# A change to a kernel

A Trainium2 kernel in Tile for eight cores. Each change is traced through the code before it is run; then its result is given, and at the end why.

## The inputs

From the reference program:

~~~python
kernel_name = 'mk_seq_preln_d1_jaxref_r4_ef20d3'
~~~

The reference program's inputs, by name, type and shape, before any split over the cores:

~~~text
L0_attn_x: bfloat16 [8, 1024, 256]
L0_attn_in_proj_w: bfloat16 [1024, 256]
L0_attn_conv_w: bfloat16 [512, 1, 4]
L0_attn_x_proj_w: bfloat16 [96, 512]
L0_attn_dt_proj_w: bfloat16 [512, 64]
L0_attn_dt_proj_b: bfloat16 [512]
L0_attn_A_log: bfloat16 [512, 16]
L0_attn_D: bfloat16 [512]
L0_attn_out_proj_w: bfloat16 [256, 512]
L0_ffn_Ws1: bfloat16 [256, 128]
L0_ffn_Ws2: bfloat16 [128, 256]
L0_ffn_W1: bfloat16 [8, 256, 128]
L0_ffn_W2: bfloat16 [8, 128, 256]
L0_ffn_Wr: bfloat16 [256, 8]
~~~

## The kernel

This version passes the check below.

~~~python
import concourse.bass as bass
from concourse import mybir
from concourse.libnrt import PhysicalAddress, get_dma_mask_from_physical, logical_to_physical_core_id
from concourse.masks import make_identity
BF = mybir.dt.bfloat16
F32 = mybir.dt.float32
AF = mybir.ActivationFunctionType
OP = mybir.AluOpType
CHUNKS = [256, 512, 256]
L, DM, ED, NS, R, K, NE, FF = 1024, 256, 512, 16, 64, 4, 8, 128
NI = ED // 128
GROUPS = [list(range(8))]
def input_shard_spec():
    return {"L0_attn_x": (("core_a", "core_b", "hbm"), None, None)}
def kernel(tc, ins, outs):
    nc = tc.nc
    out = outs[0]
    PS = bass.MemoryType.PSUM
    with (
        tc.tile_pool(name="const", bufs=1) as cp,
        tc.tile_pool(name="pre", bufs=2) as pp,
        tc.tile_pool(name="scan", bufs=4) as sp,
        tc.tile_pool(name="post", bufs=2) as qp,
        tc.tile_pool(name="dram", bufs=2, space=bass.MemoryType.DRAM) as dp,
        tc.tile_pool(name="psb", bufs=2, space=PS) as psb,
        tc.tile_pool(name="psy", bufs=1, space=PS) as psy,
        tc.tile_pool(name="psw", bufs=3, space=PS) as psw,
    ):
        x = ins["L0_attn_x"]
        xs = cp.tile([128, 8, DM], BF, name="xs")
        def load_x(c):
            nc.sync.dma_start(
                out=xs[:, 2 * c : 2 * c + 2, :],
                in_=x[0, 256 * c : 256 * c + 256, :].rearrange("(j p) d -> p j d", p=128),
            )
        win = cp.tile([128, 2, NI, DM], BF, name="win")
        wsrc = ins["L0_attn_in_proj_w"].rearrange("(h p i) d -> p h i d", h=2, p=128)
        convw = cp.tile([128, NI, K], BF, name="convw")
        xw = cp.tile([96, ED], BF, name="xw")
        dtw = cp.tile([128, NI, R], BF, name="dtw")
        alog = cp.tile([128, NI, NS], BF, name="alog")
        dtb_b = cp.tile([128, NI], BF, name="dtb_b")
        dsk = cp.tile([128, NI], BF, name="dsk")
        wo = cp.tile([128, 2, ED], BF, name="wo")
        w1 = cp.tile([128, 2, NE + 1, FF], BF, name="w1")
        w2 = cp.tile([128, NE + 1, DM], BF, name="w2")
        wr = cp.tile([128, 2, NE], BF, name="wr")
        ident = cp.tile([128, 128], BF, name="ident")
        mhalf = cp.tile([128, 1], F32, name="mhalf")
        sel = cp.tile([NE, NE, 128], BF, name="sel")
        wk = cp.tile([128, 2, K, NI, 128], BF, name="wk")
        wz = cp.tile([128, 2, NI, 128], BF, name="wz")
        xwT = cp.tile([128, NI, 96], BF, name="xwT")
        dtwT = cp.tile([R, NI, 128], BF, name="dtwT")
        aneg = cp.tile([128, NI, NS], F32, name="aneg")
        dtb = cp.tile([128, NI], F32, name="dtb")
        diagD = cp.tile([128, NI, 128], BF, name="diagD")
        xnT = cp.tile([128, 2, 3 + L], BF, name="xnT")
        hlast = cp.tile([128, NI, NS], BF, name="hlast")
        woT = cp.tile([128, NI, DM], BF, name="woT")
        def ln_stats(src, NT, pool, tag):
            st = pool.tile([128, NT, nc.vector.BN_STATS_DIM], F32, name="st" + tag)
            mv = pool.tile([128, NT, 2], F32, name="mv" + tag)
            for j in range(NT):
                nc.vector.bn_stats(st[:, j, :], src[:, j, :])
                nc.vector.bn_aggr(mv[:, j, :], st[:, j, :])
            rs = pool.tile([128, NT], F32, name="rs" + tag)
            nc.vector.tensor_scalar_add(rs[:], mv[:, :, 1], 1.0e-5)
            nc.gpsimd.tensor_tensor(out=rs[:], in0=rs[:], in1=mhalf[:].to_broadcast([128, NT]), op=OP.pow)
            return mv, rs
        def ln_apply(src, NT, dst, mv, rs):
            for j in range(NT):
                nc.vector.tensor_scalar(
                    out=dst[:, j, :], in0=src[:, j, :], scalar1=mv[:, j, 0:1], scalar2=rs[:, j : j + 1],
                    op0=OP.subtract, op1=OP.mult,
                )
        def norm_transpose(xn, NT):
            ps = psw.tile([128, 2, NT * 128], BF, name="w")
            for a in range(2):
                for j in range(NT):
                    nc.tensor.transpose(ps[:, a, j * 128 : j * 128 + 128], xn[:, j, a * 128 : a * 128 + 128], ident[:])
            return ps
        def diag_vector(dst, src, n):
            nc.vector.tensor_tensor(
                out=dst, in0=ident[:].unsqueeze(1).to_broadcast([128, n, 128]),
                in1=src.unsqueeze(2).to_broadcast([128, n, 128]), op=OP.mult,
            )
        def diag_pool(dst, src, n):
            nc.gpsimd.affine_select(
                dst, src.unsqueeze(2).to_broadcast([128, n, 128]),
                pattern=[[0, n], [1, 128]], compare_op=OP.is_equal, fill=0.0, base=0, channel_multiplier=-1,
            )
        def silu2(dst, ps):
            th = pp.tile([128, ps.shape[1]], F32, name="th")
            nc.scalar.activation(th[:], ps[:], AF.Tanh, scale=0.5)
            nc.vector.scalar_tensor_tensor(out=dst, in0=th[:], scalar=1.0, in1=ps[:], op0=OP.add, op1=OP.mult)
        def conv(s, i):
            t0, T = s["t0"], s["T"]
            ps = psw.tile([128, T], F32, name="w")
            for q in range(2 * K):
                a, k = q // K, q % K
                nc.tensor.matmul(
                    ps[:], lhsT=wk[:, a, k, i, :], rhs=xnT[:, a, t0 + k : t0 + k + T],
                    start=(q == 0), stop=(q == 2 * K - 1),
                )
            return ps
        def zproj(s, i):
            t0, T = s["t0"], s["T"]
            ps = psw.tile([128, T], F32, name="w")
            for a in range(2):
                nc.tensor.matmul(ps[:], lhsT=wz[:, a, i, :], rhs=xnT[:, a, 3 + t0 : 3 + t0 + T], start=(a == 0), stop=(a == 1))
            return ps
        def xproj(s):
            T, NT, xc = s["T"], s["NT"], s["xc"]
            pd = psw.tile([96, T], F32, name="w")
            for i in range(NI):
                nc.tensor.matmul(pd[:], lhsT=xwT[:, i, :], rhs=xc[:, i, :], start=(i == 0), stop=(i == NI - 1))
            pb = psw.tile([128, NT, NS], F32, name="w")
            for j in range(NT):
                for i in range(NI):
                    nc.tensor.matmul(
                        pb[:, j, :], lhsT=xc[:, i, j * 128 : j * 128 + 128], rhs=xwT[:, i, R : R + NS],
                        start=(i == 0), stop=(i == NI - 1),
                    )
            return pd, pb
        def c_rows(s, dbc):
            T = s["T"]
            cdr = dp.tile([NS, T], BF, name="cdr")
            nc.sync.dma_start(out=cdr[:], in_=dbc[80:96, :])
            cbc = s["cbc"] = pp.tile([128, NS, T], BF, name="cbc", tag=f"cbc{T}", bufs=1)
            nc.sync.dma_start(out=cbc[:], in_=cdr[:].flatten().partition_broadcast(128))
        def soft(s, i, dbc):
            pt = psw.tile([128, s["T"]], F32, name="w")
            nc.tensor.matmul(pt[:], lhsT=dtwT[:, i, :], rhs=dbc[0:R, :], start=True, stop=True)
            nc.scalar.activation(s["delta"][:, i, :], pt[:], AF.Softplus, bias=dtb[:, i : i + 1])
        def dx_transpose(s, j, dx):
            px = psw.tile([128, NI, 128], BF, name="w")
            for i in range(NI):
                nc.tensor.transpose(px[:, i, :], dx[:, i, j * 128 : j * 128 + 128], ident[:])
            return px
        def tiles(s):
            T, NT = s["T"], s["T"] // 128
            s["NT"], s["j0"] = NT, s["t0"] // 128
            s["xc"] = pp.tile([128, NI, T], BF, name="xc", tag=f"xc{T}", bufs=1)
            s["delta"] = pp.tile([128, NI, T], F32, name="delta", tag=f"delta{T}", bufs=1)
            s["diagb"] = pp.tile([128, NT, NS, 128], BF, name="diagb", tag=f"diagb{T}", bufs=1)
            s["dxT"] = pp.tile([128, NT, NI, 128], BF, name="dxT", tag=f"dxT{T}", bufs=1)
            s["a0"] = None
        def spin(n):
            t = psy.tile([128, 128], F32, name="y")
            for _ in range(n):
                nc.tensor.matmul(t[:], lhsT=ident[:], rhs=ident[:], start=True, stop=True)
        def startup(s, nxt):
            T, NT = s["T"], s["T"] // 128
            load_x(0)
            nc.scalar.dma_start(out=win[:, 0], in_=wsrc[:, 0])
            nc.sync.dma_start(out=convw[:], in_=ins["L0_attn_conv_w"].rearrange("(p i) o k -> p i (o k)", p=128))
            nc.vector.memset(mhalf[:], -0.5)
            warm = pp.tile([128, 1], F32, name="warm")
            nc.scalar.activation(warm[:], mhalf[:], AF.Exp)
            make_identity(nc, ident[:])
            spin(30)
            nc.scalar.dma_start(out=win[:, 1], in_=wsrc[:, 1])
            nc.sync.dma_start(out=xw[:], in_=ins["L0_attn_x_proj_w"][:, :])
            nc.sync.dma_start(out=dtw[:], in_=ins["L0_attn_dt_proj_w"].rearrange("(p i) r -> p i r", p=128))
            load_x(1)
            load_x(2)
            nc.vector.memset(xnT[:, :, 0:3], 0.0)
            dg = [pp.tile([128, K, 128], BF, name="dg", bufs=4) for i in range(NI)]
            st0 = ln_stats(xs[:, 0:NT, :], NT, pp, "")
            diag_vector(dg[0][:], convw[:, 0, :], K)
            diag_vector(dg[1][:], convw[:, 1, :], K)
            diag_pool(dg[2][:], convw[:, 2, :], K)
            diag_pool(dg[3][:], convw[:, 3, :], K)
            nc.gpsimd.dma_start(out=alog[:], in_=ins["L0_attn_A_log"].rearrange("(p i) n -> p i n", p=128))
            nc.gpsimd.dma_start(out=dtb_b[:], in_=ins["L0_attn_dt_proj_b"].rearrange("(p i) -> p i", p=128))
            nc.gpsimd.dma_start(out=dsk[:], in_=ins["L0_attn_D"].rearrange("(p i) -> p i", p=128))
            xn = pp.tile([128, NT, DM], BF, name="xn")
            ln_apply(xs[:, 0:NT, :], NT, xn, *st0)
            def taps(i, ps):
                for a in range(2):
                    nc.tensor.matmul(ps[a], lhsT=win[:, 0, i, a * 128 : a * 128 + 128], rhs=dg[i][:], start=True, stop=True)
            def taps_out(i, ps):
                (nc.scalar.copy if i == 0 else nc.vector.tensor_copy)(wk[:, 0, :, i, :], ps[0])
                nc.scalar.copy(wk[:, 1, :, i, :], ps[1])
            def big():
                t = psb.tile([128, 2, K, 128], F32, name="b")
                return [t[:, 0], t[:, 1]]
            pt = [big(), big()]
            taps(0, pt[0])
            taps(1, pt[1])
            taps_out(0, pt[0])
            px = norm_transpose(xn, NT)
            pt.append([psw.tile([128, K, 128], F32, name="w")[:] for _ in range(2)])
            taps(2, pt[2])
            taps_out(1, pt[1])
            nc.vector.tensor_copy(xnT[:, :, 3 : 3 + T], px[:])
            pt.append(big())
            taps(3, pt[3])
            taps_out(2, pt[2])
            taps_out(3, pt[3])
            pc = [conv(s, 0)]
            px = psw.tile([128, NI, 96], BF, name="w")
            for i in range(NI):
                nc.tensor.transpose(px[:, i, :], xw[:, i::NI], ident[0:96, 0:96])
            nc.vector.tensor_scalar_mul(xwT[:], px[:], 0.5)
            pc.append(conv(s, 1))
            silu2(s["xc"][:, 0, :], pc[0])
            px = psw.tile([R, NI, 128], BF, name="w")
            for i in range(NI):
                nc.tensor.transpose(px[:, i, :], dtw[:, i, :], ident[:])
            nc.vector.tensor_copy(dtwT[:], px[:])
            pc.append(conv(s, 2))
            silu2(s["xc"][:, 1, :], pc[1])
            pc.append(conv(s, 3))
            silu2(s["xc"][:, 2, :], pc[2])
            silu2(s["xc"][:, 3, :], pc[3])
            nc.vector.tensor_copy(dtb[:], dtb_b[:])
            pz = psb.tile([128, 2, NI, 128], F32, name="b")
            for a in range(2):
                for i in range(NI):
                    nc.tensor.matmul(pz[:, a, i, :], lhsT=win[:, 1, i, a * 128 : a * 128 + 128], rhs=ident[:], start=True, stop=True)
            pd, pb = xproj(s)
            nc.scalar.activation(aneg[:], alog[:], AF.Exp)
            dbc = pp.tile([96, T], BF, name="dbc")
            nc.vector.tensor_copy(dbc[:], pd[:])
            bt = pp.tile([128, NT, NS], BF, name="bt")
            nc.vector.tensor_copy(bt[:], pb[:])
            c_rows(s, dbc)
            for i in range(NI):
                soft(s, i, dbc)
            spin(20)
            nc.vector.tensor_scalar_mul(aneg[:], aneg[:], -1.0)
            diagb, dxT, delta = s["diagb"], s["dxT"], s["delta"]
            diag_vector(diagb[:, 1, 0:4, :], bt[:, 1, 0:4], 4)
            for n in (0, 4):
                diag_pool(diagb[:, 0, n : n + 4, :], bt[:, 0, n : n + 4], 4)
            dx = pp.tile([128, NI, T], BF, name="dx", bufs=1)
            for i in range(NI):
                nc.vector.tensor_tensor(out=dx[:, i, :], in0=delta[:, i, :], in1=s["xc"][:, i, :], op=OP.mult)
            nc.vector.memset(delta[:, :, 0:1], 1.0e30)
            for j in range(NT):
                px = dx_transpose(s, j, dx)
                nc.vector.tensor_copy(dxT[:, j], px[:])
            s["ready"] = True
            diag_vector(diagb[:, 1, 4:8, :], bt[:, 1, 4:8], 4)
            diag_pool(diagb[:, 0, 8:16, :], bt[:, 0, 8:16], 8)
            diag_pool(diagb[:, 1, 8:16, :], bt[:, 1, 8:16], 8)
            unit_decay(units[0])
            unit_input(units[0])
            for a in range(2):
                nc.scalar.copy(wz[:, a], pz[:, a])
            unit_decay(units[1])
            spin(16)
            nxt["stats"] = ln_stats(xs[:, 2:4, :], 2, pp, "")
        def rest_loads():
            load_x(3)
            nc.sync.dma_start(out=wo[:], in_=ins["L0_attn_out_proj_w"].rearrange("(a p) e -> p a e", p=128))
            w1src = ins["L0_ffn_W1"].rearrange("e (a p) f -> p a e f", p=128)
            for a in range(2):
                nc.sync.dma_start(out=w1[:, a, 0:NE, :], in_=w1src[:, a])
            nc.sync.dma_start(out=w1[:, :, NE, :], in_=ins["L0_ffn_Ws1"].rearrange("(a p) f -> p a f", p=128))
            nc.sync.dma_start(out=w2[:, 0:NE, :], in_=ins["L0_ffn_W2"].rearrange("e f d -> f e d"))
            nc.sync.dma_start(out=w2[:, NE, :], in_=ins["L0_ffn_Ws2"][:, :])
            nc.sync.dma_start(out=wr[:], in_=ins["L0_ffn_Wr"].rearrange("(a p) e -> p a e", p=128))
        def later_weights():
            ps = psw.tile([128, NI, DM], BF, name="w")
            for i in range(NI):
                for a in range(2):
                    nc.tensor.transpose(ps[:, i, a * 128 : a * 128 + 128], wo[:, a, i::NI], ident[:])
            yield
            nc.scalar.activation(woT[:], ps[:], AF.Copy, scale=0.25)
            nc.gpsimd.tensor_copy(sel[:], ident[0:NE, 0:NE].unsqueeze(2).to_broadcast([NE, NE, 128]))
            yield
        def norm1(t0, st=None):
            j0 = t0 // 128
            xn = pp.tile([128, 2, DM], BF, name="xn")
            if st is None:
                st = ln_stats(xs[:, j0 : j0 + 2, :], 2, pp, "")
                yield
            ln_apply(xs[:, j0 : j0 + 2, :], 2, xn, *st)
            yield
            ps = norm_transpose(xn, 2)
            yield
            nc.scalar.copy(xnT[:, :, 3 + t0 : 3 + t0 + 256], ps[:])
        def pre(s):
            T = s["T"]
            tiles(s)
            NT, xc, delta, dxT, diagb = s["NT"], s["xc"], s["delta"], s["dxT"], s["diagb"]
            ps = None
            for i in range(NI):
                if ps is not None:
                    silu2(xc[:, i - 1, :], ps)
                ps = conv(s, i)
                yield
            silu2(xc[:, NI - 1, :], ps)
            yield
            pd, pb = xproj(s)
            yield
            dbc = pp.tile([96, T], BF, name="dbc")
            nc.scalar.copy(dbc[:], pd[:])
            bt = pp.tile([128, NT, NS], BF, name="bt")
            nc.scalar.copy(bt[:], pb[:])
            c_rows(s, dbc)
            HN = NS // 2
            for j in range(NT):
                if j % 4 == 1:
                    btf = pp.tile([128, NS], F32, name="btf")
                    nc.vector.tensor_copy(btf[:], pb[:, j, :])
                    for n in range(NS):
                        nc.vector.tensor_scalar_mul(diagb[:, j, n, :], ident[:], btf[:, n : n + 1])
                elif j % 4 == 3:
                    btf = pp.tile([128, NS], F32, name="btf")
                    nc.vector.tensor_copy(btf[:], pb[:, j, :])
                    s["diag_act"] = (j, btf)
                else:
                    for nh in range(2):
                        n = slice(nh * HN, nh * HN + HN)
                        diag_pool(diagb[:, j, n, :], bt[:, j, n], HN)
            yield
            dx = pp.tile([128, NI, T], BF, name="dx", bufs=1)
            for i in range(NI):
                soft(s, i, dbc)
                nc.gpsimd.tensor_tensor(out=dx[:, i, :], in0=delta[:, i, :], in1=xc[:, i, :], op=OP.mult)
            dfirst = pp.tile([128, NI], F32, name="dfirst")
            nc.scalar.copy(dfirst[:], delta[:, :, 0])
            yield
            nc.gpsimd.memset(delta[:, :, 0:1], 1.0e30)
            a0 = pp.tile([128, NI, NS], F32, name="a0")
            for i in range(NI):
                nc.scalar.activation(a0[:, i, :], aneg[:, i, :], AF.Exp, scale=dfirst[:, i : i + 1])
            yield
            for j in range(0, NT, 2):
                px = [dx_transpose(s, j + q, dx) for q in range(2)]
                yield
                for q in range(2):
                    nc.scalar.copy(dxT[:, j + q], px[q][:])
                if j + 3 == NT - 1:
                    q, btf = s["diag_act"]
                    for n in range(NS):
                        nc.scalar.activation(diagb[:, q, n, :], ident[:], AF.Copy, scale=btf[:, n : n + 1])
            s["a0"] = a0
            s["ready"] = True
            yield
        def gate(s):
            T = s["T"]
            zs = s["zs"] = pp.tile([128, NI, T], BF, name="zs", tag=f"zs{T}", bufs=1)
            ps = None
            for i in range(NI + 1):
                if ps is not None:
                    silu2(zs[:, i - 1, :], ps)
                if i < NI:
                    ps = zproj(s, i)
                yield
        def unit_decay(u):
            s, i, g = u["s"], u["i"], u["g"]
            T, NG = s["T"], 1024 // s["T"]
            a = u["a"] = sp.tile([128, NG, T], F32, name="a")
            for n in range(NG):
                nc.scalar.activation(a[:, n, :], s["delta"][:, i, :], AF.Exp, scale=aneg[:, i, g * NG + n : g * NG + n + 1])
        def unit_input(u):
            s, i, g = u["s"], u["i"], u["g"]
            T, NT, NG = s["T"], s["NT"], 1024 // s["T"]
            carries = s["a0"] is not None
            if carries and g == 0:
                cy = s["cy"] = sp.tile([128, NS], BF, name="cy")
                nc.gpsimd.tensor_tensor(out=cy[:], in0=s["a0"][:, i, :], in1=hlast[:, i, :], op=OP.mult)
            b = u["b"] = psb.tile([128, NG, T], F32, name="b")
            NB = 512 // T
            for bk in range(NG // NB):
                ns = slice(bk * NB, bk * NB + NB)
                nn = slice(g * NG + bk * NB, g * NG + bk * NB + NB)
                for j in range(NT):
                    nc.tensor.matmul(
                        b[:, ns, j * 128 : j * 128 + 128], lhsT=s["dxT"][:, j, i, :], rhs=s["diagb"][:, j, nn, :],
                        start=(j == 0), stop=(j == NT - 1) and not carries, skip_group_check=True,
                    )
                if carries:
                    nc.tensor.matmul(b[:, ns, 0], lhsT=ident[:], rhs=s["cy"][:, nn], start=False, stop=True, skip_group_check=True)
        def unit_scan(u):
            s, i, g = u["s"], u["i"], u["g"]
            T, NG = s["T"], 1024 // s["T"]
            n0 = g * NG
            h = sp.tile([128, NG, T], BF, name="h", bufs=3)
            nc.vector.tensor_tensor_scan(
                out=h[:].rearrange("p n t -> p (n t)"), data0=u["a"][:].rearrange("p n t -> p (n t)"),
                data1=u["b"][:].rearrange("p n t -> p (n t)"), initial=0.0, op0=OP.mult, op1=OP.add,
            )
            hc = u["hc"] = sp.tile([128, NG, T], BF, name="hc", bufs=5)
            eng = nc.vector if u["k"] + 1 == len(units) else nc.gpsimd
            eng.tensor_tensor(out=hc[:], in0=h[:], in1=s["cbc"][:, n0 : n0 + NG, :], op=OP.mult)
            if s["c"] + 1 < nch:
                nc.gpsimd.tensor_copy(hlast[:, i, n0 : n0 + NG], h[:, :, T - 1])
        def unit_sum(u):
            s, i, g = u["s"], u["i"], u["g"]
            T, NG = s["T"], 1024 // s["T"]
            n0 = g * NG
            if g == 0:
                s["y"] = psy.tile([128, T], F32, name="y")
                nc.tensor.matmul(s["y"][:], lhsT=diagD[:, i, :], rhs=s["xc"][:, i, :], start=True, stop=False)
            y = s["y"]
            for n in range(NG):
                nc.tensor.matmul(y[:], lhsT=ident[:], rhs=u["hc"][:, n, :], start=False, stop=(n0 + n == NS - 1))
            if n0 + NG == NS:
                if i == 0:
                    s["yg"] = pp.tile([128, NI, T], BF, name="yg", tag=f"yg{T}", bufs=1)
                nc.vector.tensor_tensor(out=s["yg"][:, i, :], in0=y[:], in1=s["zs"][:, i, :], op=OP.mult)
        def mix(s, j):
            ps = psw.tile([128, DM], F32, name="w")
            nc.tensor.matmul(ps[:], lhsT=ident[:], rhs=xs[:, s["j0"] + j, :], start=True, stop=False)
            for i in range(NI):
                nc.tensor.matmul(ps[:], lhsT=s["yg"][:, i, j * 128 : j * 128 + 128], rhs=woT[:, i, :], start=False, stop=(i == NI - 1))
            return ps
        def logits(s, xT):
            NT = s["NT"]
            ps = psw.tile([128, NT, NE], F32, name="w")
            for j in range(NT):
                for a in range(2):
                    nc.tensor.matmul(ps[:, j, :], lhsT=xT[:, a, j * 128 : j * 128 + 128], rhs=wr[:, a, :], start=(a == 0), stop=(a == 1))
            return ps
        def gap(s, ps):
            NT = s["NT"]
            lg = qp.tile([128, NT, NE], F32, name="lg")
            nc.vector.tensor_copy(lg[:], ps[:])
            mx = qp.tile([128, NT, 8], F32, name="mx")
            for j in range(NT):
                nc.vector.max(mx[:, j, :], lg[:, j, :])
            pr = qp.tile([128, NT], F32, name="pr")
            nc.vector.tensor_tensor(out=pr[:], in0=mx[:, :, 1], in1=mx[:, :, 0], op=OP.subtract)
            return lg, mx, pr
        def bias(s, lg, mx, pr):
            NT = s["NT"]
            nc.scalar.activation(pr[:], pr[:], AF.Exp)
            mk = qp.tile([128, NT, NE], F32, name="mk")
            nc.vector.tensor_tensor(out=mk[:], in0=lg[:], in1=mx[:, :, 0:1].to_broadcast([128, NT, NE]), op=OP.is_ge)
            nc.vector.tensor_scalar(out=pr[:], in0=pr[:], scalar1=1.0, scalar2=1.0, op0=OP.add, op1=OP.is_le)
            nc.vector.tensor_tensor(out=mk[:], in0=mk[:], in1=pr[:].unsqueeze(2).to_broadcast([128, NT, NE]), op=OP.mult)
            mb = qp.tile([128, NT, NE], BF, name="mb")
            nc.vector.tensor_scalar(out=mb[:], in0=mk[:], scalar1=1.0, scalar2=1.0e30, op0=OP.subtract, op1=OP.mult)
            return mb
        def bias_transpose(s, mb):
            ps = psw.tile([NE, s["T"]], BF, name="w")
            for j in range(s["NT"]):
                nc.tensor.transpose(ps[:, j * 128 : j * 128 + 128], mb[:, j, :], ident[:])
            return ps
        def up(ps, m, xT):
            for a in range(2):
                nc.tensor.matmul(ps, lhsT=w1[:, a, m, :], rhs=xT[:, a, :], start=(a == 0), stop=(a == 1 and m == NE), skip_group_check=True)
        def masked(ps, m, mT):
            if m < NE:
                nc.tensor.matmul(ps, lhsT=sel[:, m, :], rhs=mT[:], start=False, stop=True, skip_group_check=True)
        def down(j, hT, ps):
            for m in ORDER:
                nc.tensor.matmul(ps[:], lhsT=hT[:, m, j * 128 : j * 128 + 128], rhs=w2[:, m, :], start=(m == ORDER[0]), stop=(m == ORDER[-1]))
        def post(s):
            T, NT = s["T"], s["NT"]
            x1 = qp.tile([128, NT, DM], F32, name="x1", bufs=1)
            ps = None
            for j in range(NT + 1):
                if ps is not None:
                    nc.scalar.copy(x1[:, j - 1, :], ps[:])
                if j < NT:
                    ps = mix(s, j)
                yield
            stt = ln_stats(x1, NT, qp, "2")
            yield
            xn = qp.tile([128, NT, DM], BF, name="xn2", bufs=1)
            ln_apply(x1, NT, xn, *stt)
            yield
            yield
            xT = qp.tile([128, 2, T], BF, name="xT", bufs=1)
            ps = norm_transpose(xn, NT)
            yield
            nc.scalar.copy(xT[:], ps[:])
            yield
            ps = logits(s, xT)
            g = gap(s, ps)
            yield
            yield
            mb = bias(s, *g)
            yield
            ps = bias_transpose(s, mb)
            yield
            mT = qp.tile([NE, T], BF, name="mT")
            nc.scalar.copy(mT[:], ps[:])
            yield
            hT = qp.tile([128, NE + 1, T], BF, name="hT", bufs=1)
            ps = None
            for q in range(len(ORDER) + 1):
                if ps is not None:
                    m = ORDER[q - 1]
                    r = qp.tile([128, T], BF, name="r")
                    nc.scalar.activation(r[:], ps[:], AF.Relu)
                    if T == 512 and m % 2:
                        nc.vector.tensor_tensor(out=hT[:, m, :], in0=r[:], in1=r[:], op=OP.mult)
                    else:
                        nc.scalar.activation(hT[:, m, :], r[:], AF.Square)
                if q < len(ORDER):
                    ps = psw.tile([128, T], F32, name="w")
                    up(ps[:], ORDER[q], xT)
                    masked(ps[:], ORDER[q], mT)
                yield
            fin = qp.tile([128, NT, DM], BF, name="fin", bufs=1)
            for j in range(NT):
                ps = psw.tile([128, DM], F32, name="w")
                down(j, hT, ps)
                nc.vector.tensor_tensor(out=fin[:, j, :], in0=ps[:], in1=x1[:, j, :], op=OP.add)
                yield
            send(s, fin)
            yield
        def last_post(s):
            T, NT = s["T"], s["NT"]
            x1 = qp.tile([128, NT, DM], F32, name="x1", bufs=1)
            ps = [mix(s, j) for j in range(NT)]
            for j in range(NT):
                nc.scalar.copy(x1[:, j, :], ps[j][:])
            stt = ln_stats(x1, NT, qp, "2")
            xn = qp.tile([128, NT, DM], BF, name="xn2", bufs=1)
            ln_apply(x1, NT, xn, *stt)
            xT = qp.tile([128, 2, T], BF, name="xT", bufs=1)
            ps = norm_transpose(xn, NT)
            nc.scalar.copy(xT[:, 0], ps[:, 0])
            nc.vector.tensor_copy(xT[:, 1], ps[:, 1])
            g = gap(s, logits(s, xT))
            pre_act = {NE: psy.tile([128, T], F32, name="y")[:]}
            big = [psb.tile([128, 4, T], F32, name="b") for _ in range(2)]
            for m in range(NE):
                pre_act[m] = big[m // 4][:, m % 4, :]
            up(pre_act[NE], NE, xT)
            def ups(lo, hi):
                for q in range(lo, hi, 2):
                    for a in range(2):
                        for m in (q, q + 1):
                            nc.tensor.matmul(
                                pre_act[m], lhsT=w1[:, a, m, :], rhs=xT[:, a, :], start=(a == 0 and m == q), stop=False, skip_group_check=True
                            )
            ups(0, 4)
            mb = bias(s, *g)
            ps = bias_transpose(s, mb)
            ups(4, NE)
            mT = qp.tile([NE, T], BF, name="mT")
            nc.vector.tensor_copy(mT[:], ps[:])
            hT = qp.tile([128, NE + 1, T], BF, name="hT", bufs=1)
            for m in ORDER:
                masked(pre_act[m], m, mT)
            for m in ORDER:
                r = qp.tile([128, T], F32, name="rl", bufs=4)
                nc.scalar.activation(r[:], pre_act[m], AF.Relu)
                nc.vector.scalar_tensor_tensor(out=hT[:, m, :], in0=pre_act[m], scalar=0.0, in1=r[:], op0=OP.max, op1=OP.mult)
            fin = qp.tile([128, NT, DM], BF, name="fin", bufs=1)
            pf = [psw.tile([128, DM], F32, name="w") for j in range(NT)]
            for m in ORDER:
                for j in range(NT):
                    nc.tensor.matmul(pf[j][:], lhsT=hT[:, m, j * 128 : j * 128 + 128], rhs=w2[:, m, :], start=(m == ORDER[0]), stop=(m == ORDER[-1]))
            for j in range(NT):
                nc.vector.tensor_tensor(out=fin[:, j, :], in0=pf[j][:], in1=x1[:, j, :], op=OP.add)
            for _ in receive(st[1]):
                pass
            send(s, fin)
        def send(s, fin):
            c, t0, T, NT = s["c"], s["t0"], s["T"], s["NT"]
            for arm in tc.SwitchCoreId([mybir.EngineType.Pool]):
                rank = arm.logical % 8
                root = arm.logical - rank
                phys = [logical_to_physical_core_id(root + q, arm.node_id_4) for q in range(8)]
                assert phys[rank] == arm.pa.phys
                if rank != 0:
                    pa = PhysicalAddress.from_phys(phys[0], node_id=arm.node_id_4)
                    cc.remote_dma(
                        every[c][rank].rearrange("(j p) d -> p j d", p=128), fin[:], remote_sem=cc.sems[c], pid=pa.pnc, routing_id=pa.rid,
                        dma_engine_mask=get_dma_mask_from_physical(phys[rank], phys[0]),
                    )
            nc.sync.dma_start(out=out[0, t0 : t0 + T, :].rearrange("(j p) d -> p j d", p=128), in_=fin[:])
        def receive(s):
            c, t0, T, NT = s["c"], s["t0"], s["T"], s["NT"]
            ev = every[c]
            for arm in tc.SwitchCoreId([mybir.EngineType.Pool, mybir.EngineType.SP]):
                rank = arm.logical % 8
                root = arm.logical - rank
                phys = [logical_to_physical_core_id(root + q, arm.node_id_4) for q in range(8)]
                if rank == 0:
                    inc = sum(get_dma_mask_from_physical(p, phys[0]).bit_count() for p in phys[1:])
                    if c == 0:
                        cc.wait_entry_barrier(synchronizes=[e[:] for e in every])
                    cc.wait_inc(cc.sems[c], inc, acquire=[ev[:]])
                    nc.sync.dma_start(out=out[1:8, t0 : t0 + T, :], in_=ev[1:8])
            yield
        LAG = 3
        ORDER = [NE] + list(range(NE))
        nch = len(CHUNKS)
        t0s = [sum(CHUNKS[:c]) for c in range(nch)]
        every = [dp.tile([8, CHUNKS[c], DM], BF, name=f"every{c}", bufs=1) for c in range(nch)]
        st = [dict(c=c, t0=t0s[c], T=CHUNKS[c]) for c in range(nch)]
        units = [
            dict(s=st[c], i=i, g=g) for c in range(nch) for i in range(NI) for g in range(NS * CHUNKS[c] // 1024)
        ]
        for k, u in enumerate(units):
            u["k"] = k
        def chain(*gens):
            for g in gens:
                yield from g
        def sub(c):
            if c == 1:
                g = norm1(t0s[1] + 256)
                h = norm1(t0s[1], st[1]["stats"])
                done = object()
                while (next(h, done), next(g, done)) != (done, done):
                    yield
            else:
                yield from norm1(t0s[c])
        def dprep():
            diag_pool(diagD[:], dsk[:], NI)
            yield
        def idle(n):
            for _ in range(n):
                yield
        work = [
            [(chain(dprep(), gate(st[0])), 2), (chain(sub(1), pre(st[1]), gate(st[1])), 1)],
            [(chain(gate(st[1]), sub(2), pre(st[2]), gate(st[2])), 1), (chain(later_weights(), idle(2), post(st[0]), idle(4), receive(st[0])), 1)],
            [(chain(idle(5), post(st[1])), 2)],
        ]
        work[0][1] = (chain(sub(1), pre(st[1])), 1)
        E = mybir.EngineType
        with tc.collective(replica_groups=GROUPS, shared_outs=[e[:] for e in every], sems=nch) as cc:
            with tc.manual_schedule(engines={E.Activation, E.PE, E.DVE, E.Pool}):
                tiles(st[0])
                startup(st[0], st[1])
            rest_loads()
            with tc.manual_schedule(engines={E.Activation, E.PE, E.Pool}):
                for k, u in enumerate(units):
                    c = u["s"]["c"]
                    for v, fn in ((k + 2, unit_decay), (k + 1, unit_input)):
                        if v < len(units):
                            assert "ready" in units[v]["s"], (k, v)
                            fn(units[v])
                    unit_scan(u)
                    if k >= LAG:
                        unit_sum(units[k - LAG])
                    for g, r in work[c]:
                        for _ in range(r + (r == 1 and k < 3)):
                            next(g, None)
                    if k + 1 == len(units) or units[k + 1]["s"]["c"] != c:
                        for g, _ in work[c]:
                            print("left", c, sum(1 for _ in g))
                for u in units[-LAG:]:
                    unit_sum(u)
                last_post(st[2])
                for _ in receive(st[2]):
                    pass
~~~

## The check

Each version is built for the chip and then run in the instruction-level simulator with its race detector on. The run must end, and the outputs must be finite and agree with the reference within bounds. A version can fail by a data race, a semaphore race, a deadlock, NaN or inf, wrong values, a read of memory that it has not written, or a refusal by the build. The simulator fills memory that was never written with NaN and refuses most reads of bytes that still belong to an earlier tile. Tile gives a tile its slot at its first write; tiles of one tag take their slots in the order in which the code first writes them, while other ready work may be reordered; a deadlock over slots is found when the kernel is built.

## Change 1, to the kernel above

~~~diff
--- before.py
+++ after.py
@@ -47,6 +47,7 @@
         wr = cp.tile([128, 2, NE], BF, name="wr")
         ident = cp.tile([128, 128], BF, name="ident")
         mhalf = cp.tile([128, 1], F32, name="mhalf")
+        eps = cp.tile([128, 1], F32, name="eps")
         sel = cp.tile([NE, NE, 128], BF, name="sel")
         wk = cp.tile([128, 2, K, NI, 128], BF, name="wk")
         wz = cp.tile([128, 2, NI, 128], BF, name="wz")
@@ -156,14 +157,15 @@
             nc.scalar.dma_start(out=win[:, 0], in_=wsrc[:, 0])
             nc.sync.dma_start(out=convw[:], in_=ins["L0_attn_conv_w"].rearrange("(p i) o k -> p i (o k)", p=128))
             nc.vector.memset(mhalf[:], -0.5)
+            nc.vector.memset(eps[:], 1.0e-5)
             warm = pp.tile([128, 1], F32, name="warm")
             nc.scalar.activation(warm[:], mhalf[:], AF.Exp)
             make_identity(nc, ident[:])
             spin(30)
             nc.scalar.dma_start(out=win[:, 1], in_=wsrc[:, 1])
+            load_x(1)
             nc.sync.dma_start(out=xw[:], in_=ins["L0_attn_x_proj_w"][:, :])
             nc.sync.dma_start(out=dtw[:], in_=ins["L0_attn_dt_proj_w"].rearrange("(p i) r -> p i r", p=128))
-            load_x(1)
             load_x(2)
             nc.vector.memset(xnT[:, :, 0:3], 0.0)
             dg = [pp.tile([128, K, 128], BF, name="dg", bufs=4) for i in range(NI)]
@@ -177,6 +179,7 @@
             nc.gpsimd.dma_start(out=dsk[:], in_=ins["L0_attn_D"].rearrange("(p i) -> p i", p=128))
             xn = pp.tile([128, NT, DM], BF, name="xn")
             ln_apply(xs[:, 0:NT, :], NT, xn, *st0)
+            sta = ln_stats(xs[:, 2:4, :], 2, pp, "")
             def taps(i, ps):
                 for a in range(2):
                     nc.tensor.matmul(ps[a], lhsT=win[:, 0, i, a * 128 : a * 128 + 128], rhs=dg[i][:], start=True, stop=True)
@@ -213,7 +216,10 @@
             pc.append(conv(s, 2))
             silu2(s["xc"][:, 1, :], pc[1])
             pc.append(conv(s, 3))
+            stb = ln_stats(xs[:, 4:6, :], 2, pp, "")
             silu2(s["xc"][:, 2, :], pc[2])
+            xna, xnb = [pp.tile([128, 2, DM], BF, name="xn") for _ in range(2)]
+            ln_apply(xs[:, 2:4, :], 2, xna, *sta)
             silu2(s["xc"][:, 3, :], pc[3])
             nc.vector.tensor_copy(dtb[:], dtb_b[:])
             pz = psb.tile([128, 2, NI, 128], F32, name="b")
@@ -229,7 +235,8 @@
             c_rows(s, dbc)
             for i in range(NI):
                 soft(s, i, dbc)
-            spin(20)
+            pna = norm_transpose(xna, 2)
+            spin(12)
             nc.vector.tensor_scalar_mul(aneg[:], aneg[:], -1.0)
             diagb, dxT, delta = s["diagb"], s["dxT"], s["delta"]
             diag_vector(diagb[:, 1, 0:4, :], bt[:, 1, 0:4], 4)
@@ -239,6 +246,7 @@
             for i in range(NI):
                 nc.vector.tensor_tensor(out=dx[:, i, :], in0=delta[:, i, :], in1=s["xc"][:, i, :], op=OP.mult)
             nc.vector.memset(delta[:, :, 0:1], 1.0e30)
+            ln_apply(xs[:, 4:6, :], 2, xnb, *stb)
             for j in range(NT):
                 px = dx_transpose(s, j, dx)
                 nc.vector.tensor_copy(dxT[:, j], px[:])
@@ -251,8 +259,10 @@
             for a in range(2):
                 nc.scalar.copy(wz[:, a], pz[:, a])
             unit_decay(units[1])
-            spin(16)
-            nxt["stats"] = ln_stats(xs[:, 2:4, :], 2, pp, "")
+            pnb = norm_transpose(xnb, 2)
+            for q, pn in enumerate((pna, pnb)):
+                nc.vector.tensor_copy(xnT[:, :, 3 + T + 256 * q : 3 + T + 256 * q + 256], pn[:])
+            spin(8)
         def rest_loads():
             load_x(3)
             nc.sync.dma_start(out=wo[:], in_=ins["L0_attn_out_proj_w"].rearrange("(a p) e -> p a e", p=128))
@@ -310,21 +320,26 @@
                     for n in range(NS):
                         nc.vector.tensor_scalar_mul(diagb[:, j, n, :], ident[:], btf[:, n : n + 1])
                 elif j % 4 == 3:
-                    btf = pp.tile([128, NS], F32, name="btf")
-                    nc.vector.tensor_copy(btf[:], pb[:, j, :])
-                    s["diag_act"] = (j, btf)
+                    btl = pp.tile([128, NS], F32, name="btf")
+                    nc.vector.tensor_copy(btl[:], pb[:, j, :])
                 else:
                     for nh in range(2):
                         n = slice(nh * HN, nh * HN + HN)
                         diag_pool(diagb[:, j, n, :], bt[:, j, n], HN)
+            def diag_act(q):
+                if NT == 4:
+                    for n in range(4 * q, 4 * q + 4):
+                        nc.scalar.activation(diagb[:, 3, n, :], ident[:], AF.Copy, scale=btl[:, n : n + 1])
             yield
             dx = pp.tile([128, NI, T], BF, name="dx", bufs=1)
             for i in range(NI):
                 soft(s, i, dbc)
-                nc.gpsimd.tensor_tensor(out=dx[:, i, :], in0=delta[:, i, :], in1=xc[:, i, :], op=OP.mult)
+                (nc.vector if i % 2 else nc.gpsimd).tensor_tensor(out=dx[:, i, :], in0=delta[:, i, :], in1=xc[:, i, :], op=OP.mult)
             dfirst = pp.tile([128, NI], F32, name="dfirst")
             nc.scalar.copy(dfirst[:], delta[:, :, 0])
-            yield
+            diag_act(0)
+            yield
+            diag_act(1)
             nc.gpsimd.memset(delta[:, :, 0:1], 1.0e30)
             a0 = pp.tile([128, NI, NS], F32, name="a0")
             for i in range(NI):
@@ -332,13 +347,10 @@
             yield
             for j in range(0, NT, 2):
                 px = [dx_transpose(s, j + q, dx) for q in range(2)]
+                diag_act(2 + j // 2)
                 yield
                 for q in range(2):
                     nc.scalar.copy(dxT[:, j + q], px[q][:])
-                if j + 3 == NT - 1:
-                    q, btf = s["diag_act"]
-                    for n in range(NS):
-                        nc.scalar.activation(diagb[:, q, n, :], ident[:], AF.Copy, scale=btf[:, n : n + 1])
             s["a0"] = a0
             s["ready"] = True
             yield
@@ -358,6 +370,9 @@
             a = u["a"] = sp.tile([128, NG, T], F32, name="a")
             for n in range(NG):
                 nc.scalar.activation(a[:, n, :], s["delta"][:, i, :], AF.Exp, scale=aneg[:, i, g * NG + n : g * NG + n + 1])
+            if u["k"] + 1 == len(units):
+                lnw = sp.tile([128, 1], F32, name="lnw", bufs=1)
+                nc.scalar.activation(lnw[:], eps[:], AF.Ln)
         def unit_input(u):
             s, i, g = u["s"], u["i"], u["g"]
             T, NT, NG = s["T"], s["NT"], 1024 // s["T"]
@@ -381,7 +396,7 @@
             s, i, g = u["s"], u["i"], u["g"]
             T, NG = s["T"], 1024 // s["T"]
             n0 = g * NG
-            h = sp.tile([128, NG, T], BF, name="h", bufs=3)
+            h = sp.tile([128, NG, T], BF, name="h", bufs=4)
             nc.vector.tensor_tensor_scan(
                 out=h[:].rearrange("p n t -> p (n t)"), data0=u["a"][:].rearrange("p n t -> p (n t)"),
                 data1=u["b"][:].rearrange("p n t -> p (n t)"), initial=0.0, op0=OP.mult, op1=OP.add,
@@ -455,13 +470,12 @@
         def post(s):
             T, NT = s["T"], s["NT"]
             x1 = qp.tile([128, NT, DM], F32, name="x1", bufs=1)
-            ps = None
-            for j in range(NT + 1):
-                if ps is not None:
-                    nc.scalar.copy(x1[:, j - 1, :], ps[:])
-                if j < NT:
-                    ps = mix(s, j)
-                yield
+            for j in range(0, NT, 2):
+                ps = [mix(s, j + q) for q in range(2)]
+                yield
+                for q in range(2):
+                    nc.scalar.copy(x1[:, j + q, :], ps[q][:])
+            yield
             stt = ln_stats(x1, NT, qp, "2")
             yield
             xn = qp.tile([128, NT, DM], BF, name="xn2", bufs=1)
@@ -511,12 +525,20 @@
         def last_post(s):
             T, NT = s["T"], s["NT"]
             x1 = qp.tile([128, NT, DM], F32, name="x1", bufs=1)
-            ps = [mix(s, j) for j in range(NT)]
-            for j in range(NT):
-                nc.scalar.copy(x1[:, j, :], ps[j][:])
-            stt = ln_stats(x1, NT, qp, "2")
+            po = [mix(s, j) for j in range(NT)]
+            sn = qp.tile([128, NT, nc.vector.BN_STATS_DIM], F32, name="st2")
+            mv = qp.tile([128, NT, 2], F32, name="mv2")
+            rs = qp.tile([128, NT], F32, name="rs2")
             xn = qp.tile([128, NT, DM], BF, name="xn2", bufs=1)
-            ln_apply(x1, NT, xn, *stt)
+            for j in range(NT):
+                nc.vector.bn_stats(sn[:, j, :], po[j][:])
+                nc.vector.bn_aggr(mv[:, j, :], sn[:, j, :])
+            nc.scalar.activation(rs[:], mv[:, :, 1], AF.Ln, bias=eps[:])
+            nc.scalar.activation(rs[:], rs[:], AF.Exp, scale=-0.5)
+            for j in range(NT):
+                nc.scalar.copy(x1[:, j, :], po[j][:])
+            ln_apply(x1, NT, xn, mv, rs)
+            spin(24)
             xT = qp.tile([128, 2, T], BF, name="xT", bufs=1)
             ps = norm_transpose(xn, NT)
             nc.scalar.copy(xT[:, 0], ps[:, 0])
@@ -537,21 +559,25 @@
             ups(0, 4)
             mb = bias(s, *g)
             ps = bias_transpose(s, mb)
-            ups(4, NE)
             mT = qp.tile([NE, T], BF, name="mT")
             nc.vector.tensor_copy(mT[:], ps[:])
+            ups(4, 6)
             hT = qp.tile([128, NE + 1, T], BF, name="hT", bufs=1)
-            for m in ORDER:
+            for m in range(4):
                 masked(pre_act[m], m, mT)
-            for m in ORDER:
+            ups(6, 8)
+            for m in range(4, 8):
+                masked(pre_act[m], m, mT)
+            LAST = [NE, 0, 2, 1, 3, 4, 6, 5, 7]
+            for m in LAST:
                 r = qp.tile([128, T], F32, name="rl", bufs=4)
                 nc.scalar.activation(r[:], pre_act[m], AF.Relu)
                 nc.vector.scalar_tensor_tensor(out=hT[:, m, :], in0=pre_act[m], scalar=0.0, in1=r[:], op0=OP.max, op1=OP.mult)
             fin = qp.tile([128, NT, DM], BF, name="fin", bufs=1)
             pf = [psw.tile([128, DM], F32, name="w") for j in range(NT)]
-            for m in ORDER:
+            for m in LAST:
                 for j in range(NT):
-                    nc.tensor.matmul(pf[j][:], lhsT=hT[:, m, j * 128 : j * 128 + 128], rhs=w2[:, m, :], start=(m == ORDER[0]), stop=(m == ORDER[-1]))
+                    nc.tensor.matmul(pf[j][:], lhsT=hT[:, m, j * 128 : j * 128 + 128], rhs=w2[:, m, :], start=(m == LAST[0]), stop=(m == LAST[-1]))
             for j in range(NT):
                 nc.vector.tensor_tensor(out=fin[:, j, :], in0=pf[j][:], in1=x1[:, j, :], op=OP.add)
             for _ in receive(st[1]):
@@ -599,15 +625,6 @@
         def chain(*gens):
             for g in gens:
                 yield from g
-        def sub(c):
-            if c == 1:
-                g = norm1(t0s[1] + 256)
-                h = norm1(t0s[1], st[1]["stats"])
-                done = object()
-                while (next(h, done), next(g, done)) != (done, done):
-                    yield
-            else:
-                yield from norm1(t0s[c])
         def dprep():
             diag_pool(diagD[:], dsk[:], NI)
             yield
@@ -615,11 +632,10 @@
             for _ in range(n):
                 yield
         work = [
-            [(chain(dprep(), gate(st[0])), 2), (chain(sub(1), pre(st[1]), gate(st[1])), 1)],
-            [(chain(gate(st[1]), sub(2), pre(st[2]), gate(st[2])), 1), (chain(later_weights(), idle(2), post(st[0]), idle(4), receive(st[0])), 1)],
+            [(chain(dprep(), gate(st[0])), 2), (pre(st[1]), 1)],
+            [(chain(gate(st[1]), norm1(t0s[2]), pre(st[2]), gate(st[2])), 1), (chain(later_weights(), idle(2), post(st[0]), idle(4), receive(st[0])), 1)],
             [(chain(idle(5), post(st[1])), 2)],
         ]
-        work[0][1] = (chain(sub(1), pre(st[1])), 1)
         E = mybir.EngineType
         with tc.collective(replica_groups=GROUPS, shared_outs=[e[:] for e in every], sems=nch) as cc:
             with tc.manual_schedule(engines={E.Activation, E.PE, E.DVE, E.Pool}):
@@ -634,16 +650,20 @@
                             assert "ready" in units[v]["s"], (k, v)
                             fn(units[v])
                     unit_scan(u)
+                    for g, r in work[c]:
+                        for _ in range(r):
+                            next(g, None)
                     if k >= LAG:
                         unit_sum(units[k - LAG])
-                    for g, r in work[c]:
-                        for _ in range(r + (r == 1 and k < 3)):
-                            next(g, None)
                     if k + 1 == len(units) or units[k + 1]["s"]["c"] != c:
                         for g, _ in work[c]:
-                            print("left", c, sum(1 for _ in g))
+                            if c + 1 < nch:
+                                for _ in g:
+                                    pass
                 for u in units[-LAG:]:
                     unit_sum(u)
+                for _ in work[nch - 1][0][0]:
+                    pass
                 last_post(st[2])
                 for _ in receive(st[2]):
                     pass
~~~

### Trace

1. Hunks in order.
 - `eps` [128,1] F32 and its memset; `load_x(1)` moved earlier on the sync queue.
 - Startup: stats `sta`, `stb` (tags `st`, `mv`, `rs`, two slots each), `xna`, `xnb` (tag `xn`, two slots), `pna`, `pnb` (psw tag `w`, three slots), two DVE copies into `xnT`, shorter spins.
 - `pre`: diagonals of j=3 made in quarters by `diag_act`; part of `dx` goes to DVE.
 - `unit_decay`: last unit writes `lnw`. `h` goes from 3 to 4 slots.
 - `post`: mix in pairs. `last_post`: stats from PSUM, Ln/Exp for the inverse root, other expert order.
 - Work lists: `sub` removed. Main loop: generator steps now run before `unit_sum`, the extra step for k<3 is gone, and draining changes.

2. Startup stats. Is a third set short of a slot? `st0` is read by `ln_apply(xs[:, 0:NT, :], NT, xn, *st0)`, ahead of `sta` on DVE. `stb` is written after that and takes `st0`'s slot while `sta` keeps the other. Pool's pow for `sta` waits for DVE stats that need only `load_x(1)`, so no cycle forms. For `xn`: `xna` takes slot two, and `xnb` takes the slot of `xn`, whose transposes come long before.

3. PSUM in startup. `pna` stays open until the end. Tiles of `w` after the four `soft` tiles: `pna`, `px` j=0, `px` j=1, `pnb`. The fourth needs one release; `nc.vector.tensor_copy(dxT[:, j], px[:])` for j=0 gives it, and on DVE that copy precedes the copies that read `pna` and `pnb`. Each is 2*256*2 = 1024 B, within one bank. psb 4 banks, psy 1, psw 3: still 8.

4. `xnT` coverage. Startup writes columns 0:3 and 3:259; the loop writes 259:515 (q=0) and 515:771 (q=1). Chunk 1 conv reads 256+k to 768+k, at most column 770; `zproj` reads 259:771. Chunk 2 reads 768 onward, with 771:1027 from `norm1(t0s[2])`. All are written beforehand in program order.

5. `pre` for chunk 1: `diag_act` gets q = 0, 1, 2, 3, so n runs 0..15, and `btl` exists because j=3 is reached with NT=4. For NT=2 the `if NT == 4` guards it. Yields: four convs, silu, xproj, dbc, dx, a0, two transposes, ready: 12. At one per unit, `ready` is set at k=11. The assertion for `units[16]` comes at k=14, which leaves three units to spare.

6. psw with paired mix: `post(st[0])` holds two tiles at k=20, when the other generator is on its fifth `gate` step and allocates none. At k=33 two `px` tiles and one expert tile are open; ACT's Relu on the old expert tile releases it before the next needs it. No slot cycle shows there.

7. Now the reordered main loop. Units: chunk 0 has 4*4 = 16 (k 0..15), chunk 1 has 4*8 = 32 (k 16..47), chunk 2 has 16 (k 48..63). First trips: at k=0 `dprep` and the first `gate` step run; `unit_sum(units[0])` at k=3 needs `diagD`, already written. Unit 3, the first to need `zs`, is summed at k=6, when the gate has finished. For chunk 1, `gate(st[1])` runs k=16..20 and unit 23 is summed at k=26.

8. Does each `post` still come after all four parts of its `yg`? For chunk 0: `later_weights` uses steps at k=16, 17, `idle(2)` k=18, 19, and the first step of `post` is at k=20. Unit 15 is summed at k=18. The margin is two units, so chunk 0 is in order.

9. The same for chunk 1: `[(chain(idle(5), post(st[1])), 2)]`. Two steps per unit: k=48 takes idle yields 1 and 2, k=49 takes 3 and 4, k=50 takes 5 and then enters `post`. That first step executes `ps = [mix(s, j + q) for q in range(2)]` for j=0 before any yield.
 `mix` loops over all four i and uses `lhsT=s["yg"][:, i, j * 128 : j * 128 + 128]`.

10. Who writes `yg[:, 3]` for chunk 1? Only `nc.vector.tensor_tensor(out=s["yg"][:, i, :], ...)` in `unit_sum`, when `n0 + NG == NS`. With NG=2 that is g=7, hence unit 16+24+7 = 47. The call is `unit_sum(units[k - LAG])` with LAG=3, so k=50. Before the change it stood ahead of the generator steps and the two met in the right order at k=50. Now the generator loop runs first at k=50, then `unit_sum(units[47])`.

11. Could scheduling repair it? PE is in `manual_schedule`, so the mix matmuls precede the y matmuls of unit 47 on its queue. Dependencies follow program order: the later DVE write is a write-after-read against the matmul, so it waits for the read. The order is therefore certain.
 Is something older there? `yg` has its own tag `yg512` with `bufs=1`, used only by chunk 1; parts 0..2 were written by units 23, 31 and 39, and part 3 by nobody. The matmuls for i=3 read 256 tokens' worth of never-written SBUF, filled with NaN.

12. Remaining places. `last_post`: `po` takes two psw tiles, `norm_transpose` the third, and `logits` can reuse one after DVE and ACT have read `po`; `spin(24)` takes the psy tile after the last `yg` product. `eps` is written in startup before Ln uses it, and the bias is a legal [128,1] F32 operand. `LAST` holds all nine experts once. Start flags in `ups` stay one per bank: T=256 puts two experts in each 2 KiB bank and `a == 0 and m == q` clears it once. That matches the rule the Trainium skill gives in "PSUM — Partial Sum Buffer", that the first group alone clears the bank and the other overwrites.
 The step count 5+28 = 33 against 32 leaves `send(st[1])` to the new drain, which precedes `receive(st[1])`.

13. Forecast: the startup and tail changes hold on the printed lines. The loop reorder makes the first `mix` of chunk 1 read `yg[:, 3]` one call before its write, on every schedule. NaN would follow downstream, but the unwritten read comes first.

Verdict before the run: it reads memory that it has not written, or goes out of bounds (chance of passing: 4 in 100).

### Result

The version read memory that it had not written, or went out of bounds.

~~~text
concourse.bass_interp.WorkerFailure: Worker process crashed during simulation: 1 (exit code 1), 3 (exit code 1)
Worker 1 raised RuntimeError: Attempt to read data for sbuf tensor yg_1341 (id: 189) accessed memory that's uninitialized
(The other workers' errors are in this exception's `raised`, and on stderr.)
~~~

## Trying a fix

Steps 9 to 11 found this fault: `yg_1341` is the `yg512` tile, whose part 3 is written only by `unit_sum(units[47])` at k=50. A repair must put the first `mix` later; one more idle step moves it to k=51 and keeps the loop reorder.

~~~diff
--- before.py
+++ after.py
@@ -635,5 +635,5 @@
             [(chain(dprep(), gate(st[0])), 2), (pre(st[1]), 1)],
             [(chain(gate(st[1]), norm1(t0s[2]), pre(st[2]), gate(st[2])), 1), (chain(later_weights(), idle(2), post(st[0]), idle(4), receive(st[0])), 1)],
-            [(chain(idle(5), post(st[1])), 2)],
+            [(chain(idle(6), post(st[1])), 2)],
         ]
         E = mybir.EngineType
~~~

Idle steps now fill k=48 to 50, so `unit_sum(units[47])` precedes the first `mix` at k=51. The generator has 6+28 = 34 steps against 32 in the loop; the last `down` and `send(st[1])` fall to the final drain, still before `last_post` and its `receive(st[1])`. No other generator runs in chunk 2 to compete for psw slots. What remains is an error in the new tail that the first fault hid. Chance of passing: 87 in 100.

The patched version passed the check.

The run confirms that six idle yields put the first `mix` of chunk 1 after its last input, and that the reworked tail passes in the simulator; the patched version was not run on a chip. It cures the fault and keeps the reorder, at the price of one generator step of lead for `post(st[1])`, which is half a trip at two steps per unit. The try's "must put the first `mix` later" is too strong: `unit_sum` back ahead of the generator loop would also do, at the reorder's expense.

## Why change 1 failed

The rule comes from the check: bytes must be written before they are read. Tile makes a later write wait for an earlier read and cannot supply the missing value. Before the change the sum stood ahead of the generator steps of the same trip, which protected the entry to `post`. By the code a chip would be harmed too: the products would use whatever bytes lay there (not run).

The trace in hindsight. The forecast was right. Steps 9 to 11 decided it, and they hold on recount. The patched version, whose only difference is `idle(6)`, passes, which settles the doubts of steps 2 to 6 and 12 about slots, `xnT` coverage and the reworked tail, for the simulator only. The count in step 12 becomes 6+28 = 34 against 32 steps, so the new drain runs the last `down` and `send(st[1])`, still ahead of `receive(st[1])`.

To carry over. When a loop body's generator steps move ahead of a lagged call that produces their input, recount on which trip each generator first reads against the trip that writes the last part; a delay such as `idle(5)` that fitted the old order can be one short.
